# A change to a kernel

A Trainium2 kernel in raw Bass. Each change is traced through the code before it is run; then its result is given, and at the end why.

## The inputs

The reference program's inputs, by name, type and shape:

~~~text
x: float32 [128, 32, 128]
ctx_1024: float32 [128, 257, 128]
mask_BxSxS2_ik1: int32 [128, 32, 257]
L0_xattn_Wq: float32 [128, 128]
L0_xattn_bq: float32 [128]
L0_xattn_Wk: float32 [128, 128]
L0_xattn_bk: float32 [128]
L0_xattn_Wv: float32 [128, 128]
L0_xattn_bv: float32 [128]
L0_xattn_Wo: float32 [128, 128]
L0_xattn_bo: float32 [128]
L0_attn_w_q: float32 [128, 128]
L0_attn_w_k: float32 [128, 32]
L0_attn_w_v: float32 [128, 32]
L0_attn_w_o: float32 [128, 128]
L0_ffn_Wg: float32 [128, 8]
L0_ffn_W1: float32 [8, 128, 256]
L0_ffn_W2: float32 [8, 256, 128]
~~~

## The kernel

This version passes the check below. Parts that the changes do not touch are left out, as marked.

~~~python
from contextlib import ExitStack
import numpy as np
import concourse.bass as bass
from concourse import mybir
F32 = mybir.dt.float32
I32 = mybir.dt.int32
F32R = mybir.dt.float32r
BF16 = mybir.dt.bfloat16
ALU = mybir.AluOpType
ACT = mybir.ActivationFunctionType
AX_X = mybir.AxisListType.X
P = 128
# ... lines 13 to 16 left out
BIG = float(2.0 ** 100)
EPS = 1e-5
DENSE = 16
SORTED = 16
SLOTS = (SORTED * P + 8 * (P - 1)) // P
ROW = 2 * P + 2
NOWHERE = 1 << 16
def shape_constants(B, S):
    c = np.arange(P)
    one = np.float32
    out = {}
    out["ident"] = np.eye(P, dtype=one)
    out["headmask"] = (((c % 32) // HD)[:, None] == np.arange(4)[None, :]).astype(one)
    f = (c % HD) % 4
    inv = (1.0 / np.float32(10000.0) ** (np.arange(4, dtype=one) * 2.0 / HD)).astype(one)
    ang = (np.arange(S, dtype=one)[None, :] * inv[f][:, None]).astype(one)
    sign = np.where(c % HD < 4, -1.0, 1.0).astype(one)[:, None]
    out["rope"] = np.concatenate([np.cos(ang), np.sin(ang) * sign], axis=1).astype(one)
    e, t = c % 8, c // 8
    same = e[:, None] == e[None, :]
    out["same_expert"] = same.astype(one)
    out["earlier_tile"] = (same & (t[:, None] < t[None, :])).astype(one)
    head = c // HD
    out["head16"] = (head[:, None] == np.arange(16)[None, :]).astype(one)
    out["same_query"] = (c[:, None] % SQ == c[None, :] % SQ).astype(one)
    i, k = np.arange(SORTED), np.arange(SLOTS)
    reset = np.broadcast_to((np.arange(8 * SORTED) % SORTED != 0), (P, 8 * SORTED))
# ... lines 44 to 50 stand in the diff
_CONSTS = ["ident", "headmask", "rope", "same_expert", "earlier_tile", "rank", "head16", "same_query", "sorting"]
def perceiver_block(nc, x, ctx_in, mask, Wq, bq, Wk, bk, Wv, bv, Wo, bo,
                    w_q, w_k, w_v, w_o, Wg, W1, W2,
                    c_ident, c_head, c_rope, c_same, c_earlier, c_rank, c_head16, c_query, c_sort, out):
    NB, S, D = x.shape
    S2 = ctx_in.shape[1]
    T = NB * S
    NT = T // P
    KC = (S2 - 1) // P
    E, F = Wg.shape[1], W1.shape[2]
    FC = F // P
    CAP = max(1, T // E)
    assert (D, S, NB % BT, S2 - KC * P, E) == (P, SQ, 0, 1, 8)
    SCALE = 1.0 / float(np.sqrt(np.float32(HD)))
    HALVES = NT // 16
    NP = NB // 2
    KEYS = KC * P
    LATE = DENSE // 4
    assert NT == DENSE + SORTED and E * SORTED == P
    with ExitStack() as ctx:
        def sb(name, shape, dt=F32):
            return ctx.enter_context(nc.sbuf_tensor(name, shape, dt))
# ... lines 73 to 77 left out
        psum = [banks01[0][:, :], banks01[1][:, :]] + [EB[:, k, :] for k in range(NG)] \
# ... lines 79 to 82 left out
        same = sb("same", [P, P])
# ... lines 84 to 102 left out
        wqk = sb("wqk", [P, 4, P])
        wg_s = sb("wg_s", [P, E])
        X = sb("X", [P, NT, P])
        QT = sb("QT", [P, T])
        OT = sb("OT", [P, T])
        stats = sb("stats", [P, NT, 6])
        mv = sb("mv", [P, NT, 2])
        std = sb("std", [P, NT])
        rstd = sb("rstd", [P, NT])
        shift = sb("shift", [P, NT])
        STAT = sb("STAT", [P, NT, BT, 2, NG])
        ML = sb("ML", [P, NT], I32)
        MLB = sb("MLB", [P, NT])
        VL = sb("VL", [P, P])
        xn = sb("xn", [P, 2, 4, P])
        xg = sb("xg", [P, 2, 512])
        XV = sb("XV", [P, 4, 2, P])
        xt = XV[:, :, 0, :]
        KB = sb("KB", [P, 4, BT, NG, SQ])
# ... lines 122 to 133 stand in the diff
        KLT = sbc("KLT", [P, NB])
        KLB = sbc("KLB", [P, NB, 16])
        DIFF = sbc("DIFF", [P, 2, 4, NT, NG])
        MIN = sbc("MIN", [P, 4, NT, NG])
        TOTAL = sbc("TOTAL", [P, 4, NT, NG])
        COEF = sbc("COEF", [P, 2, NT, 4 * NG])
        VLT = sbc("VLT", [P, NT, P])
        OC = sbc("OC", [P, 2, BT * P])
        CX = sbc("CX", [P, 4, 2, KEYS // 32, 32])
        MK = sbc("MK", [P, 4, 2, KEYS], I32)
        MZ = sbc("MZ", [P, 4, 2, KEYS], BF16)
        CT = sbc("CT", [P, 2, 2 * KEYS])
        KS = sbc("KS", [P, 2, 2 * KEYS])
        VT = sbc("VT", [P, 4, 2 * KEYS])
        QB = sbc("QB", [P, 2, BT, 4, SQ])
        PR = sbc("PR", [P, BT, NG, KEYS])
        PT = sbc("PT", [P, 2, 2, NG, KEYS])
        cross.close()
        W1H = sb("W1H", [P, E, F], F32R)
# ... lines 153 to 155 left out
        PAY = sb("PAY", [P, SORTED, ROW])
        QKR = sb("QKR", [P, 4, 2, P])
# ... lines 158 to 167 left out
        XSL = sb("XSL", [P, SLOTS - SORTED, ROW])
        GROUPS = [0, 1, 4, 8, 12, 16, SLOTS]
        def row(t):
            return PAY[:, t, :] if t < SORTED else XSL[:, t - SORTED, :]
# ... lines 172 to 180 left out
        HST = xg[:, :, :].rearrange("p a c -> p (a c)")[:, 0:3 * F].rearrange("p (t f) -> p t f", t=3)
        CNT, CUM, FULL = (xt[:, k, :].rearrange("p (e i) -> p e i", e=E) for k in range(3))
        TILES = sb("TILES", [P, 3, E])
        SLOTF = sb("SLOTF", [P, SORTED])
        SLOT = sb("SLOT", [P, SORTED], I32)
        PAST = sb("PAST", [1, SLOTS, E])
        OWNF = sb("OWNF", [1, SLOTS])
        OWN = sb("OWN", [1, SLOTS], I32)
        SPREAD = TQ
        RTO = xg
        OTP = SX
        ELAST = DIFF[:, 1, :, :, :]
        CLAST = xt[:, 0, :]
        CLT = xt[:, 1, :]
        v_last = nc.dram_tensor("v_last", (NB, P), F32, kind="Internal").ap()
        rows_in = nc.dram_tensor("rows_in", (SLOTS * P, ROW), F32, kind="Internal").ap()
        assert NB == P
        PRB = sb("PRB", [P, NT, E])
        rmx = sb("rmx", [P, NT])
# ... lines 200 to 208 stand in the diff
        KEY = sb("KEY", [P, NT, E])
        RT = sb("RT", [P, NT, E])
        any_ = sb("any_", [P, NT])
        GATE = sb("GATE", [P, NT, E])
        HT = [[TQ[:, FC * k + j, :, :].rearrange("p w c -> p (w c)") for j in range(FC)] for k in range(2)]
        KEPT = [[OT[:, e * 512:(e + 1) * 512] for e in range(E)],
                [(KB if e < 4 else QD)[:, e % 4, :, :, :].rearrange("p b h q -> p (b h q)") for e in range(E)],
                [(SX if e < 4 else SP)[:, e % 4, :, :].rearrange("p b k -> p (b k)") for e in range(E)],
                [QT[:, e * 512:(e + 1) * 512] for e in range(E)]]
        NLX = 4
        ld_x = [sem(f"ld_x{j}") for j in range(NLX)]
        ld_q = sem("ld_q")
        ld_wx = sem("ld_wx")
        ld_s = sem("ld_s")
        ld_ffn = sem("ld_ffn")
        dve_c = sem("dve_c")
        n0_std = sem("n0_std")
        n0_rstd = sem("n0_rstd")
        n0_xn = sem("n0_xn")
# ... lines 228 to 327 left out
        t_pe = sem("t_pe")
        t_dve = sem("t_dve")
# ... lines 330 to 332 left out
        f_y = sem("f_y")
        f_keep = sem("f_keep")
        f_late = sem("f_late")
        fill_ok = sem("fill_ok")
        filled = sem("filled")
        pay_x = sem("pay_x")
        s_gate = sem("s_gate")
        s_slot = sem("s_slot")
        s_own = sem("s_own")
        sent = sem("sent")
        ld_w = sem("ld_w")
        ld_row = [sem(f"ld_row{k}") for k in range(len(GROUPS) - 1)]
        s_t = sem("s_t")
        s_xt = sem("s_xt")
        s_h = sem("s_h")
        s_g = sem("s_g")
        s_y = sem("s_y")
        s_f = sem("s_f")
        st_row = sem("st_row")
        st_out = sem("st_out")
# ... lines 353 to 359 stand in the diff
        def pair(i, r):
            return 4 * i + r, r % 4, 2 * i + r // 2
        def step_range(eng, step):
            for p in range(8):
                step(p // 4, p % 4)
            with eng.Fori(2, NP // 4 - 1) as i:
                for r in range(4):
                    step(i, r)
            for p in range(NP - 4, NP):
                step(p // 4, p % 4)
        def static(t):
            return isinstance(t, int)
        def pipeline(eng, stages, n, width, lags):
            def step(t, j):
                for lag, body in stages:
                    if not isinstance(t, int) or 0 <= t - lag < n:
                        body(t - lag, (j - lag) % width)
            fill = width * ((lags + width - 1) // width + 1)
            for t in range(fill):
# ... lines 379 to 385 left out
        def mm(o, l, r, start=True, stop=True):
            return nc.tensor.matmul(o, l, r, start=start, stop=stop, skip_group_check=True)
# ... lines 388 to 391 left out
        small_s = [(sw_q, w_q), (sw_k, w_k), (sw_v, w_v), (same, c_same), (earlier, c_earlier),
                   (rank, c_rank), (wg_s, Wg), (sort_c, c_sort)]
# ... lines 394 to 397 left out
        def _(sp):
# ... lines 399 to 403 left out
            def load_pair(p, k, first):
# ... lines 405 to 414 left out
                for e in range(2):
                    sp.dma_start(MK[:, k, e, :], mask[bass.ds(2 * p + e, 1), :, 0:KEYS]
                                 .broadcast_to([4, SQ, KEYS])).then_inc(ld_mask[k], 16)
# ... lines 418 to 428 left out
            for b in range(BT):
                sp.dma_start(VLT[b * SQ:(b + 1) * SQ, :, :],
                             v_last.rearrange("(i b a) c -> b a i c", b=BT, a=1)[b].broadcast_to([SQ, NT, P]))\
                    .then_inc(ld_vl, 16)
            sp.wait_ge(fill_ok, 2)
            sp.dma_start(rows_in.rearrange("(k p) c -> p k c", p=P),
                         fill[:, :].rearrange("p (a c) -> p a c", a=1).broadcast_to([P, SLOTS, ROW]))\
# ... lines 436 to 445 left out
            own = [sp.value_load(OWN[0:1, t:t + 1], min_val=0, max_val=E - 1) for t in range(SLOTS)]
            sp.wait_ge(f_late, 4 * (E + E // 2))
            for t in range(SLOTS):
                sp.dma_start(expert_w1(t), W1[bass.ds(own[t], 1), :, :].rearrange("a c f -> c (a f)")).then_inc(ld_w, 16)
            sp.wait_ge(sent, 16 * SORTED)
            for k, (a, z) in enumerate(zip(GROUPS, GROUPS[1:])):
                dst = PAY[:, a:z, :] if a < SORTED else XSL[:, a - SORTED:z - SORTED, :]
# ... lines 453 to 457 left out
            sp.wait_ge(st_row, 16 * SLOTS)
        @block.scalar
        def _(act):
# ... lines 461 to 463 left out
            for j, bvec in enumerate((bq, bk, bv)):
# ... lines 465 to 500 left out
            def exponents(i, r, g):
                p, k, t = pair(i, r)
                act.wait_ge(dve_min, 4 * p + (g + 1))
                for e in range(2):
                    b = 2 * (k % 2) + e
                    nc.scalar.activation(PR[:, b, g, :], EB[:, g, e * KEYS:(e + 1) * KEYS], ACT.Exp,
                                         bias=STAT[:, bass.ds(t, 1), b, 1, g:g + 1].rearrange("p a g -> p (a g)"),
                                         scale=-1.0,
                                         accum_out=STAT[:, bass.ds(t, 1), b, 0, g:g + 1]
# ... lines 510 to 528 left out
            def spread(u, j):
# ... lines 530 to 532 left out
                nc.scalar.activation(SPREAD[:, j, :, :].rearrange("p i (h d) -> p (i h) d", d=HD),
                                     COEF[:, 0, 4 * u:4 * u + 4, :].rearrange("p i (h a) -> p (i h) a", a=1)
                                     .broadcast_to([P, 64, HD]), ACT.Copy).then_inc(act_spread, 1)
# ... lines 536 to 580 left out
            def own_keys(t, j):
                act.wait_ge(a_qk, t + 1)
                wait_reuse(act, a_s, t - 3)
                for g in range(NG):
                    rows = slice(g * 32, g * 32 + 32)
                    last = nc.scalar.activation(KB[rows, j, :, g, :],
                                                QKR[rows, j, 1, :].rearrange("p (b k) -> p b k", b=BT), ACT.Copy)
# ... lines 588 to 607 left out
            def gelu(i, e):
                u = i * E + e
                for j in range(FC):
                    act.wait_ge(f_h, u * FC + (j + 1))
                    if j == 0 and not (isinstance(u, int) and u < 2):
                        act.wait_ge(f_y, u - 1)
                    nc.scalar.activation(HT[e % 2][j], psum[2 * (e % 2) + j][:, :], ACT.Gelu)\
                        .then_inc(f_g, 1)
            def keep(i, e):
                act.wait_ge(f_y, i * E + e + 1)
# ... lines 618 to 631 left out
            for t in range(SLOTS + 1):
                if t < SLOTS:
# ... lines 634 to 637 left out
        def _(pool):
# ... lines 639 to 642 left out
            nc.gpsimd.memset(fill[:, ROW - 1:ROW].bitcast(I32), NOWHERE).then_inc(fill_ok, 1)
# ... lines 644 to 647 left out
            nc.gpsimd.tensor_scalar(SEL_Q[:, :], query[:, :], BIG, None, ALU.mult).then_inc(sel_ok, 1)
            def queries_by_head(t, k, first):
                if not first:
                    pool.wait_ge(pe_s, 2 * t - 2)
                nc.gpsimd.tensor_tensor(
                    QB[:, k, :, :, :],
                    QT[:, bass.ds(t * P, P)].rearrange("p (b a q) -> p b a q", b=BT, a=1).broadcast_to([P, BT, 4, SQ]),
                    headmask[:, :].rearrange("p (a h c) -> p a h c", a=1, c=1).broadcast_to([P, BT, 4, SQ]),
                    ALU.mult).then_inc(pool_q, 1)
            def masked_keys(k):
                nc.gpsimd.tensor_scalar(MZ[:, k, :, :], MK[:, k, :, :], 0.0, None, ALU.is_equal).then_inc(pool_m, 1)
            def keep_own(t, k):
                pool.wait_ge(ev_o, 2 * t + 2)
                own = OC[:, k, :].rearrange("p (b h q) -> p b h q", b=BT, h=4)
                nc.gpsimd.tensor_tensor(
                    own, own, headmask[:, :].rearrange("p (a h c) -> p a h c", a=1, c=1).broadcast_to([P, BT, 4, SQ]),
                    ALU.mult).then_inc(pool_c, 1)
                pool.wait_ge(pool_c, 2 * t + 1)
                nc.gpsimd.tensor_tensor(own[:, :, 0:2], own[:, :, 0:2], own[:, :, 2:4], ALU.add).then_inc(pool_c, 1)
                pool.wait_ge(pool_c, 2 * t + 2)
                nc.gpsimd.tensor_tensor(OT[:, bass.ds(t * P, P)].rearrange("p (b q) -> p b q", b=BT),
                                        own[:, :, 0], own[:, :, 1], ALU.add).then_inc(pool_o, 1)
# ... lines 670 to 681 left out
            nc.gpsimd.tensor_tensor(X[:, :, :], X[:, :, :],
                                    BROW[:, :].rearrange("p (a c) -> p a c", a=1).broadcast_to([P, NT, P]),
                                    ALU.add).then_inc(x_biased, 1)
# ... lines 685 to 687 left out
            nc.gpsimd.tensor_tensor(
                KLB[:, :, :], KLT[:, :].rearrange("p (n a) -> p n a", a=1).broadcast_to([P, NB, 16]),
                head16[:, :].rearrange("p (a h) -> p a h", a=1).broadcast_to([P, NB, 16]), ALU.mult)\
                .then_inc(klb_ok, 1)
            pool.wait_ge(ld_ml, 16)
            nc.gpsimd.tensor_scalar(MLB[:, :], ML[:, :], 0.0, BIG, ALU.is_equal, ALU.mult).then_inc(mlb_ok, 1)
# ... lines 694 to 698 left out
            def coefficients(c):
                cs = slice(8 * c, 8 * c + 8)
                pool.wait_ge(m_inv, c + 1)
                for w in range(2):
                    nc.gpsimd.tensor_tensor(COEF[:, w, cs, :].rearrange("p i (g k) -> p k i g", g=NG),
                                            DIFF[:, w, :, cs, :], TOTAL[:, :, cs, :], ALU.mult).then_inc(m_coef, 1)
            def last_values(u, j):
# ... lines 706 to 708 left out
                nc.gpsimd.tensor_tensor(SPREAD[:, 2 + j, :, :].rearrange("p i (h d) -> p (i h) d", d=HD),
                                        VLT[:, 4 * u:4 * u + 4, :].rearrange("p i (h d) -> p (i h) d", d=HD),
                                        COEF[:, 1, 4 * u:4 * u + 4, :].rearrange("p i (h a) -> p (i h) a", a=1)
                                        .broadcast_to([P, 64, HD]), ALU.mult).then_inc(pool_clv, 1)
            def weigh_out(u, j):
                pool.wait_ge(act_r, u + 1)
                wait_reuse(pool, dve_otn, u - 1)
                nc.gpsimd.tensor_tensor(OTP[:, j, :, :].rearrange("p n k -> p (n k)"), OT[:, u * 512:(u + 1) * 512],
                                        RTO[:, j, :], ALU.mult).then_inc(pool_t1, 1)
# ... lines 718 to 728 left out
            def rotate(t, j):
                pool.wait_ge(a_tq, 2 * t + 2)
                wait_reuse(pool, a_s, t - 3)
                nc.gpsimd.tensor_tensor(QKR[:, j, :, :], TQ[:, j, 0::2, :], TQ[:, j, 1::2, :], ALU.add)\
                    .then_inc(a_qk, 1)
            def spread_queries(t, j):
                pool.wait_ge(a_qk, t + 1)
                nc.gpsimd.tensor_tensor(
                    QD[:, j, :, :, :],
                    QKR[:, j, 0, :].rearrange("p (b a q) -> p b a q", b=BT, a=1).broadcast_to([P, BT, 4, SQ]),
                    headmask[:, :].rearrange("p (a h c) -> p a h c", a=1, c=1).broadcast_to([P, BT, 4, SQ]),
                    ALU.mult).then_inc(a_qd, 1)
            def normalise_probs(t, j):
                pool.wait_ge(a_inv, t + 1)
                nc.gpsimd.tensor_tensor(
                    SX[:, j, :, :], SX[:, j, :, :],
                    sinv[:, j, :].rearrange("p (n a) -> p n a", a=1).broadcast_to([P, 16, SQ]),
                    ALU.mult).then_inc(a_pn, 1)
# ... lines 747 to 756 left out
            nc.gpsimd.tensor_copy(PAY[:, :, ROW - 1].bitcast(I32), token_s).then_inc(pay_x, 1)
# ... lines 758 to 762 left out
            for i in range(SORTED):
                nc.gpsimd.indirect_dma_start(rows_in[:, :], bass.IndirectOffsetOnAxis(SLOT[:, i:i + 1], 0),
                                             PAY[:, i, :], None).then_inc(sent, 16)
            for t in range(SLOTS):
                pool.wait_ge(ld_row[group_of(t)], 16)
                pool.wait_ge(s_f, t + 1)
                nc.gpsimd.indirect_dma_start(
                    out.rearrange("b s d -> (b s) d"),
                    bass.IndirectOffsetOnAxis(row(t)[:, ROW - 1:ROW].bitcast(I32), 0),
                    row_out(t), None, bounds_check=T - 1, oob_is_err=False).then_inc(st_row, 16)
        @block.tensor
        def _(pe):
# ... lines 775 to 777 left out
            mm(psum[4][0:1, 0:P], bias[:, 2:3], wo_s[:, :]).then_inc(brow_pe, 1)
            pe.wait_ge(ones_ok, 1)
            pe.wait_ge(brow_ok, 1)
            mm(psum[5][:, 0:P], ones1[0:1, :], brow[0:1, :]).then_inc(brow_all, 1)
# ... lines 782 to 787 left out
            def queries(u, h):
                pe.wait_ge(n0_xt, u + 1)
                wait_reuse(pe, n0_qt, u - 1)
                mm(psum[2 + h][:, :], wq_s[:, :], xg[:, h, :]).then_inc(n0_q, 1)
            pipeline(pe, [(0, turn_norm), (1, queries)], NT // 4, 2, 2)
            def keys(i, r):
# ... lines 794 to 796 left out
                mm(psum[0], wk_s[:, :], CT[:, k % 2, :]).then_inc(pe_k, 1)
            def values(i, r):
# ... lines 799 to 803 left out
                for c in range(2 * KC):
                    last = mm(psum[6][:, c * P:(c + 1) * P], CT[:, k % 2, c * P:(c + 1) * P], wv_s[:, :])
                last.then_inc(pe_v, 1)
            def energies(i, r):
# ... lines 808 to 810 left out
                for g in range(NG):
                    rows = slice(32 * g, 32 * g + 32)
                    mm(EB[:, g, :], SEL_Q[rows, :], MZ[rows, k, :, :].rearrange("p e k -> p (e k)"), stop=False)
# ... lines 814 to 816 left out
                for e in range(2):
                    for g in range(NG):
                        rows = slice(32 * g, 32 * g + 32)
                        cols = slice(e * KEYS, (e + 1) * KEYS)
                        last = mm(EB[:, g, cols],
# ... lines 822 to 835 left out
            def attend(i, r):
# ... lines 837 to 840 left out
                for e in range(2):
                    b = 2 * (k % 2) + e
                    for j in range(KC):
                        for g in range(NG):
                            c = (e * KC + j) * P + 32 * g
                            last = mm(psum[6][32 * g:32 * g + 32, b * P:(b + 1) * P], VT[:, k, c:c + 32],
                                      PT[:, k % 2, e, g, j * P:(j + 1) * P], start=(j == 0), stop=(j == KC - 1))
                    last.then_inc(pe_o, 1)
            def last_energies():
                pe.wait_ge(klb_ok, 1)
                pe.wait_ge(ev_k, NP)
                for t in range(NT):
                    for b in range(BT):
                        n = t * BT + b
                        last = mm(psum[0][32 * b:32 * b + 32, 16 * t:16 * t + 16], QT[:, n * SQ:(n + 1) * SQ],
# ... lines 856 to 879 left out
            mm(psum[4][:, 0:P], CLT, wv_s[:, :]).then_inc(pe_vl, 1)
            mm(psum[5][:, 0:P], wk_s[:, :], CLT).then_inc(pe_kl, 1)
# ... lines 882 to 890 left out
            for k in range(4):
                for b in range(BT):
                    last = mm(psum[2 + k][32 * b:32 * b + 32, 0:NT * 2 * NG],
# ... lines 894 to 913 left out
            def out_project(u, j):
                pe.wait_ge(dve_otn, u + 1)
                wait_reuse(pe, dve_x1, u - 1)
                for i in range(4):
                    last = mm(psum[2 + j][:, i * P:(i + 1) * P],
# ... lines 919 to 933 left out
            def project(t, j):
                pe.wait_ge(a_xt, t + 1)
                wait_reuse(pe, a_tq, 2 * t - 2)
                for w in range(4):
                    last = mm(psum[2 + j % 2][:, w * P:(w + 1) * P], wqk[:, w, :], xt[:, j, :])
                last.then_inc(a_p, 1)
            def self_values(t, j):
                wait_reuse(pe, a_xt, t + 1)
                for b in range(BT):
                    for g in range(NG):
                        last = mm(psum[0][32 * g:32 * g + 32, P + 32 * b:P + 32 * b + 32],
                                  xt[:, j, b * SQ:(b + 1) * SQ], sw_vg[:, g, :])
                last.then_inc(a_v, 1)
            def scores(t, j):
# ... lines 948 to 950 left out
                for b in range(BT):
                    last = mm(psum[4 + j % 2][:, b * P:(b + 1) * P],
# ... lines 953 to 962 left out
            def weigh_values(t, j):
# ... lines 964 to 966 left out
                for b in range(BT):
                    for g in range(4):
                        last = mm(psum[7][32 * g:32 * g + 32, b * SQ:(b + 1) * SQ],
# ... lines 970 to 972 left out
            def project_out(t, j):
                pe.wait_ge(a_so, t + 1)
                mm(psum[7][:, P:2 * P], SO[:, j, :], sw_o[:, :]).then_inc(a_wo, 1)
# ... lines 976 to 979 left out
                wait_reuse(pe, r_xt, u - 1)
                wait_reuse(pe, r_xh, min(u - 1, LATE))
                for j in range(4):
                    pe.wait_ge(r_xn, 4 * u + (j + 1))
                    t = 4 * u + j
                    last = tr(psum[h][:, j * P:(j + 1) * P], PAY[:, t - DENSE, 0:P] if t >= DENSE else xn[:, h, j, :])
                last.then_inc(r_tr, 1)
            def logits(u, h):
                pe.wait_ge(r_xt, u + 1)
                wait_reuse(pe, r_cp, u - 1)
                for j in range(4):
                    last = mm(psum[2 + h][:, j * E:(j + 1) * E], xg[:, h, j * P:(j + 1) * P], wg_s[:, :])
                last.then_inc(r_lg, 1)
            for u in range(NT // 4 + 1):
                if u < NT // 4:
                    turn_router(u, u % 2)
                if u:
                    logits(u - 1, (u - 1) % 2)
            pe.wait_ge(ld_ffn, 32)
# ... lines 999 to 1005 stand in the diff
                        pe.wait_ge(f_g, (u - 2) * FC + (j + 1))
                    for k, (w_part, x_part) in enumerate(((W1H, XL), (W1L, XH), (W1H, XH))):
# ... lines 1008 to 1014 stand in the diff
                    pe.wait_ge(f_keep, u - 1)
                for t in range(4):
# ... lines 1017 to 1024 stand in the diff
                    for a in range(HALVES):
# ... lines 1026 to 1032 stand in the diff
                            last = mm(psum[7][:, a:a + 1], earlier[:, :] if c == a else same[:, :],
                                      tot[:, c:c + 1], start=(c == 0), stop=(c == a))
                elif k == nb + 3:
                    for a in range(HALVES):
                        last = tr(psum[6][:, a * P:(a + 1) * P], GT[:, a, :])
                else:
                    own = KEY[:, DENSE:NT, :].rearrange("p i e -> p (i e)")
                    mm(psum[7][:, 0:P], ones_s, own)
# ... lines 1041 to 1060 stand in the diff
            def turn_rows(t):
                pe.wait_ge(ld_row[group_of(t)], 16)
                if t < 2:
                    pe.wait_ge(s_slot, 1)
                wait_reuse(pe, s_xt, t - 1)
                tr(psum[6 + t % 2][:, 0:P], row(t)[:, 0:P]).then_inc(s_t, 1)
            def hidden_rows(t):
                pe.wait_ge(s_xt, t + 1)
                if t < 4:
                    pe.wait_ge(ld_w, 16 * SLOTS)
                    pe.wait_ge(f_g, LATE * E * FC)
                wait_reuse(pe, s_g, t - 3)
                for j in range(FC):
                    last = mm(psum[t % 4][:, j * P:(j + 1) * P],
                              expert_w1(t)[:, j * P:(j + 1) * P], XST[:, t % 3, :])
                last.then_inc(s_h, 1)
            def expand_rows(t):
                pe.wait_ge(s_g, t + 1)
                if t < 2:
                    pe.wait_ge(f_keep, LATE * E)
                wait_reuse(pe, s_f, t - 1)
                for j in range(FC):
                    last = mm(psum[4 + t % 2][:, 0:P], HST[:, t % 3, j * P:(j + 1) * P],
# ... lines 1084 to 1086 left out
            for t in range(SLOTS + 2):
                if t < SLOTS:
                    turn_rows(t)
                if 0 <= t - 1 < SLOTS:
# ... lines 1091 to 1094 left out
        def _(dve):
            V = nc.vector
            chain = [0]
            def link(ins):
                chain[0] += 1
                ins.then_inc(dve_c, 1)
                dve.wait_ge(dve_c, chain[0])
            def moments_to_rstd(st_sem, rs_sem, count=1, tiles=slice(0, NT), done=None):
                me, mo = stats[:, tiles, 1], stats[:, tiles, 4]
                V.tensor_tensor(mv[:, tiles, 0], me, mo, ALU.add).then_inc(dve_c, 1)
                V.tensor_tensor(mv[:, tiles, 1], me, mo, ALU.subtract).then_inc(dve_c, 1)
                V.tensor_tensor(std[:, tiles], stats[:, tiles, 2], stats[:, tiles, 5], ALU.add).then_inc(dve_c, 1)
                chain[0] += 3
                dve.wait_ge(dve_c, chain[0])
                V.tensor_tensor(mv[:, tiles, 1], mv[:, tiles, 1], mv[:, tiles, 1], ALU.mult).then_inc(dve_c, 1)
                V.tensor_scalar(std[:, tiles], std[:, tiles], 1.0 / D, EPS, ALU.mult, ALU.add).then_inc(dve_c, 1)
                V.tensor_scalar(mv[:, tiles, 0], mv[:, tiles, 0], 0.5, None, ALU.mult).then_inc(dve_c, 1)
                chain[0] += 3
                dve.wait_ge(dve_c, chain[0])
                V.scalar_tensor_tensor(std[:, tiles], mv[:, tiles, 1], 0.25, std[:, tiles], ALU.mult, ALU.add).then_inc(st_sem, 1)
                dve.wait_ge(rs_sem, count)
                link(V.reciprocal(rstd[:, tiles], std[:, tiles]))
                if done is not None:
                    V.scalar_tensor_tensor(shift[:, tiles], mv[:, tiles, 0], -1.0, rstd[:, tiles], ALU.mult, ALU.mult)\
                        .then_inc(done, 1)
            def normalise(dst, src, tile):
# ... lines 1121 to 1127 stand in the diff
                for j in range(4):
                    t = u * 4 + j
                    normalise(xn[:, h, j, :], X[:, t, :], t).then_inc(n0_xn, 1)
            for q in range(NLX):
                dve.wait_ge(ld_x[q], 16)
                with dve.Fori(q * TX // 4, (q + 1) * TX // 4) as i:
                    for j in range(4):
                        V.bn_stats(stats[:, bass.ds(i * 4 + j, 1), :].rearrange("p a s -> p (a s)"),
                                   X[:, bass.ds(i * 4 + j, 1), :].rearrange("p a c -> p (a c)"))\
                            .then_inc(dve_st1, 1)
                dve.wait_ge(dve_st1, (q + 1) * TX)
                moments_to_rstd(n0_std, n0_rstd, q + 1, slice(q * TX, (q + 1) * TX))
                if q == 1:
                    dve.wait_ge(brow_all, 1)
                    V.tensor_copy(BROW[:, :], psum[5][:, 0:P]).then_inc(brow_sp, 1)
                    dve.wait_ge(pe_clt, 1)
                    V.tensor_copy(CLT, psum[6][:, 0:P]).then_inc(dve_clt, 1)
                if q == 0:
                    dve.wait_ge(ld_q, N_Q)
                    V.tensor_scalar(qbias[:, :], bias[:, 0:1], -SCALE, None, ALU.mult).then_inc(n0_bias, 1)
                    dve.wait_ge(brow_pe, 1)
                    V.tensor_tensor(brow[:, :], brow[:, :], psum[4][0:1, 0:P], ALU.add).then_inc(brow_ok, 1)
# ... lines 1150 to 1155 stand in the diff
            qv = sw_q[:, :].rearrange("p (h a f) -> p h a f", h=NG * 4, a=2)
            kv = sw_k[:, :].rearrange("p (k g a f) -> p k g a f", k=NG, g=1, a=2)
            for a in range(2):
                for w, s in ((0, a), (1, 1 - a)):
                    V.tensor_copy(wqk[:, w, :].rearrange("p (h a f) -> p h a f", h=NG * 4, a=2)[:, :, a, :],
                                  qv[:, :, s, :])
                    last = V.tensor_copy(
                        wqk[:, 2 + w, :].rearrange("p (k g a f) -> p k g a f", k=NG, g=4, a=2)[:, :, :, a, :],
                        kv[:, :, :, s, :].broadcast_to([P, NG, 4, 4]))
            last.then_inc(wqk_ok, 1)
            def key_minimum(i, r, g):
                p, k, t = pair(i, r)
                b = 2 * (k % 2)
                if g == 0:
                    dve.wait_ge(pe_s, p + 1)
                V.tensor_reduce(STAT[:, bass.ds(t, 1), b:b + 2, 1, g:g + 1].rearrange("p a b g -> p (a b g)"),
                                EB[:, g, :].rearrange("p (e k) -> p e k", e=2), AX_X, ALU.min).then_inc(dve_min, 1)
            def evac_out(i, r):
                q, k, t = pair(i, r)
# ... lines 1175 to 1217 left out
            V.tensor_scalar(KLT[:, :], psum[5][:, 0:P], bias[:, 1:2], None, ALU.add).then_inc(klt_ok, 1)
# ... lines 1219 to 1225 left out
            for k in range(4):
                V.tensor_tensor(ELAST[:, k, :, :],
                                psum[0].rearrange("p (i g k) -> p k i g", i=NT, g=NG)[:, k],
                                MLB[:, :].rearrange("p (i a) -> p i a", a=1).broadcast_to([P, NT, NG]),
                                ALU.add).then_inc(dve_c, 1)
            chain[0] += 4
            dve.wait_ge(dve_c, chain[0])
            dve.wait_ge(pe_stat, 1)
            for k in range(4):
                V.tensor_tensor(MIN[:, k, :, :], stat[:, k, :, 1, :], ELAST[:, k, :, :], ALU.min).then_inc(dve_c, 1)
            chain[0] += 4
            dve.wait_ge(dve_c, chain[0])
# ... lines 1238 to 1243 left out
            for k in range(4):
                V.tensor_tensor(TOTAL[:, k, :, :], DIFF[:, 0, k, :, :], stat[:, k, :, 0, :], ALU.mult)\
                    .then_inc(dve_c, 1)
            chain[0] += 4
            dve.wait_ge(dve_c, chain[0])
            link(V.tensor_tensor(TOTAL[:, :, :, :], TOTAL[:, :, :, :], DIFF[:, 1, :, :, :], ALU.add))
# ... lines 1250 to 1253 left out
            def add_last(u, j):
# ... lines 1255 to 1257 left out
                V.tensor_tensor(OTP[:, 2 + j, :, :].rearrange("p n k -> p (n k)"),
                                OTP[:, j, :, :].rearrange("p n k -> p (n k)"), psum[j], ALU.add).then_inc(dve_otn, 1)
            def cross_residual(u, j):
                dve.wait_ge(pe_x1, u + 1)
                xi = X[:, 4 * u:4 * u + 4, :].rearrange("p i c -> p (i c)")
                V.tensor_tensor(xi, xi, psum[2 + j], ALU.add).then_inc(dve_x1, 1)
# ... lines 1264 to 1279 left out
            def rotary(t, j):
                dve.wait_ge(a_p, t + 1)
                wait_reuse(dve, a_qk, t - 3)
                for w in range(2):
                    V.tensor_tensor(
# ... lines 1285 to 1287 left out
                        .broadcast_to([P, 2, BT, SQ]), ALU.mult).then_inc(a_tq, 1)
            def shift_scores(t, j):
# ... lines 1290 to 1294 left out
                V.tensor_tensor(SX[:, j, :, :], psum[4 + j % 2][:, :].rearrange("p (n k) -> p n k", n=16),
                                smx[:, j, :].rearrange("p (n a) -> p n a", a=1).broadcast_to([P, 16, SQ]),
                                ALU.subtract).then_inc(a_sx, 1)
            def sum_probs(t, j):
                dve.wait_ge(a_ex, t + 1)
                V.tensor_reduce(ssum[:, j, :], SX[:, j, :, :], AX_X, ALU.add).then_inc(a_sum, 1)
# ... lines 1301 to 1303 left out
            def residual(t, j):
                dve.wait_ge(a_wo, t + 1)
                xi = X[:, bass.ds(t, 1), :].rearrange("p a c -> p (a c)")
                V.tensor_tensor(xi, xi, psum[7][:, P:2 * P], ALU.add).then_inc(a_x2, 1)
# ... lines 1308 to 1317 left out
                for j in range(4):
                    t = u * 4 + j
                    normalise(PAY[:, t - DENSE, 0:P] if t >= DENSE else xn[:, h, j, :], X[:, t, :], t).then_inc(r_xn, 1)
            def keep_logits(u, h):
                dve.wait_ge(r_lg, u + 1)
                V.tensor_copy(PRB[:, u * 4:(u + 1) * 4, :].rearrange("p i e -> p (i e)"),
                              psum[2 + h][:, 0:4 * E]).then_inc(r_cp, 1)
            for u in range(NT // 4 + 2):
                if u < NT // 4:
                    norm_router(u, u % 2)
                if u >= 2:
                    keep_logits(u - 2, u % 2)
            dve.wait_ge(r_cp, NT // 4)
            def over_experts(v):
                return v.rearrange("p (i a) -> p i a", a=1).broadcast_to([P, NT, E])
            link(V.tensor_reduce(rmx[:, :], PRB[:, :, :], AX_X, ALU.max))
            V.tensor_tensor(PRB[:, :, :], PRB[:, :, :], over_experts(rmx[:, :]), ALU.subtract).then_inc(t_act, 1)
            dve.wait_ge(t_exp, 1)
            link(V.tensor_reduce(rmx[:, :], PRB[:, :, :], AX_X, ALU.add))
            link(V.reciprocal(any_[:, :], rmx[:, :]))
# ... lines 1338 to 1361 stand in the diff
                link(V.tensor_scalar(EQ[:, a, :], PRT[:, a, :], thf, 0.0, ALU.is_equal, ALU.add,
                                     accum_out=tot[:, a:a + 1]))
            V.memset(cmpf, 0.0).then_inc(t_dve, 1)
            dve.wait_ge(t_pe, 3 + nb)
            link(V.tensor_copy(need[:, 1:2], need[:, 0:1]))
            link(V.tensor_tensor(need[:, :], need[:, :], psum[7][:, 0:HALVES], ALU.subtract))
            for a in range(HALVES):
                link(V.tensor_tensor_scan(PFX[:, a, :], EQ[:, a, :], zero_row[:, :], 0.0, ALU.add, ALU.add))
                link(V.tensor_scalar(PFX[:, a, :], PFX[:, a, :], need[:, a:a + 1], None, ALU.is_le))
            link(V.tensor_tensor(PFX[:, :, :], PFX[:, :, :], EQ[:, :, :], ALU.mult))
            V.tensor_tensor(GT[:, :, :], GT[:, :, :], PFX[:, :, :], ALU.add).then_inc(t_dve, 1)
            dve.wait_ge(t_pe, 4 + nb)
            link(V.tensor_copy(SEL[:, :, :].rearrange("p i e -> p (i e)"), psum[6][:, 0:HALVES * P]))
            def choose(a, z):
                part = slice(a, z)
                n = z - a
                def over(v):
                    return v[:, part].rearrange("p (i a) -> p i a", a=1).broadcast_to([P, n, E])
                by_rank = rank[:, :].rearrange("p (a e) -> p a e", a=1).broadcast_to([P, n, E])
                key, sel, prb, rt = KEY[:, part, :], SEL[:, part, :], PRB[:, part, :], RT[:, part, :]
                link(V.tensor_tensor(rt, prb, sel, ALU.mult))
                link(V.scalar_tensor_tensor(key, sel, -1.0, rt, ALU.add, ALU.add))
                link(V.tensor_reduce(any_[:, part], key, AX_X, ALU.max))
                link(V.tensor_scalar(rmx[:, part], any_[:, part], 0.0, None, ALU.is_lt))
                link(V.copy_predicated(key, over(rmx).bitcast(I32), prb))
                link(V.tensor_reduce(any_[:, part], key, AX_X, ALU.max))
                link(V.tensor_tensor(key, key, over(any_), ALU.is_equal))
                link(V.tensor_tensor(key, key, by_rank, ALU.mult))
                link(V.tensor_reduce(rmx[:, part], key, AX_X, ALU.max))
                return V.tensor_tensor(key, by_rank, over(rmx), ALU.is_equal)
            def gates(a, z):
                return V.tensor_tensor(GATE[:, a:z, :], KEY[:, a:z, :], PRB[:, a:z, :], ALU.mult)
            choose(DENSE, NT).then_inc(t_dve, 1)
            dve.wait_ge(t_dve, nb + 5)
            link(gates(DENSE, NT))
            def add(i, e, outputs, done):
                for t in range(4):
                    xi = X[:, bass.ds(i * 4 + t, 1), :].rearrange("p a c -> p (a c)")
                    V.scalar_tensor_tensor(xi, outputs[:, t * P:(t + 1) * P],
                                           GATE[:, bass.ds(i * 4 + t, 1), e], xi, ALU.mult, ALU.add)\
                        .then_inc(done, 1)
            V.tensor_reduce(PAY[:, :, 2 * P], GATE[:, DENSE:NT, :], AX_X, ALU.max).then_inc(s_gate, 1)
            dve.wait_ge(t_pe, 5 + nb)
# ... lines 1405 to 1408 left out
            def over_tiles(v):
                return v.rearrange("p (e a) -> p e a", a=1).broadcast_to([P, E, SORTED])
            needed, upto, base = (TILES[:, k, :] for k in range(3))
            link(V.tensor_copy(CNT[:, :, :], counted))
            link(V.tensor_tensor_scan(flat(CUM[:, :, :]), reset_s, flat(CNT[:, :, :]), 0.0, ALU.mult, ALU.add))
            link(V.tensor_tensor(FULL[:, :, :], over_tiles(CUM[:, :, SORTED - 1]),
                                 start_s.rearrange("p (a i) -> p a i", a=1).broadcast_to([P, E, SORTED]), ALU.is_gt))
            link(V.tensor_reduce(needed, FULL[:, :, :], AX_X, ALU.add))
            link(V.tensor_tensor_scan(upto, needed, zero_row[:, 0:E], 0.0, ALU.add, ALU.add))
            link(V.tensor_tensor(base, upto, needed, ALU.subtract))
            link(V.tensor_tensor(CUM[:, :, :], CUM[:, :, :], CNT[:, :, :], ALU.subtract))
            link(V.tensor_tensor(CUM[:, :, :], CUM[:, :, :], earlier_rows, ALU.add))
            link(V.scalar_tensor_tensor(CUM[:, :, :], over_tiles(base), float(P), CUM[:, :, :], ALU.mult, ALU.add))
            link(V.tensor_tensor(CUM[:, :, :], CUM[:, :, :], KEY[:, DENSE:NT, :].rearrange("p i e -> p e i"), ALU.mult))
            link(V.tensor_reduce(SLOTF[:, :], CUM[:, :, :].rearrange("p e i -> p i e"), AX_X, ALU.add))
            V.tensor_copy(SLOT[:, :], SLOTF[:, :]).then_inc(s_slot, 1)
            link(V.tensor_tensor(PAST[:, :, :], upto[0:1].rearrange("p (a e) -> p a e", a=1).broadcast_to([1, SLOTS, E]),
                                 tile_s[0:1].rearrange("p (t a) -> p t a", a=1).broadcast_to([1, SLOTS, E]), ALU.is_le))
            link(V.tensor_reduce(OWNF[:, :], PAST[:, :, :], AX_X, ALU.add))
            V.tensor_scalar(OWN[:, :], OWNF[:, :], float(E - 1), None, ALU.min).then_inc(s_own, 1)
# ... lines 1429 to 1431 left out
            def add_kept(i, e):
# ... lines 1433 to 1435 left out
                add(i, e, KEPT[i][e], f_late)
            def add_rows(t):
                dve.wait_ge(s_y, t + 1)
                V.scalar_tensor_tensor(row_out(t), psum[4 + t % 2][:, 0:P], row(t)[:, 2 * P:2 * P + 1],
                                       row(t)[:, P:2 * P], ALU.mult, ALU.add).then_inc(s_f, 1)
# ... lines 1441 to 1444 left out
            for t in range(SLOTS):
# ... lines 1446 to 1451 left out
def kernel(**inputs):
# ... lines 1453 to 1456 left out
    for name in _INS:
        a = np.ascontiguousarray(inputs[name])
        arrays["in_" + name] = a
        args.append(nc.dram_tensor("in_" + name, a.shape, mybir.dt.from_np(a.dtype), kind="ExternalInput").ap())
    B, S, D = inputs["x"].shape
    table = shape_constants(B, S)
    for name in _CONSTS:
        a = np.ascontiguousarray(table[name])
# ... lines 1465 to 1470 left out
~~~

## The check

Each version is built for the chip and then run in the instruction-level simulator with its race detector on. The run must end, and the outputs must be finite and agree with the reference within bounds. A version can fail by a data race, a semaphore race, a deadlock, NaN or inf, wrong values, a read of memory that it has not written, or a refusal by the build. The simulator fills memory that was never written with NaN and refuses most reads of bytes that still belong to an earlier tile.

## Change 1, to the kernel above

~~~diff
--- before.py
+++ after.py
@@ -44,7 +44,9 @@
     starts = np.broadcast_to(P * i, (P, SORTED))
     tiles = np.broadcast_to(k, (P, SLOTS))
     token = (DENSE + i)[None, :] * P + c[:, None]
-    out["sorting"] = np.concatenate([c[:, None] < c[None, :], np.ones((P, P)), reset, starts, tiles, token],
+    digit = np.concatenate([np.arange(1, 4) * 4 ** r for r in range(14, -1, -1)])
+    digit = np.broadcast_to(digit, (P, digit.size))
+    out["sorting"] = np.concatenate([c[:, None] < c[None, :], np.ones((P, P)), reset, starts, tiles, token, digit],
                                     axis=1).astype(one)
     out["rank"] = np.broadcast_to(8.0 - np.arange(8), (P, 8)).astype(one).copy()
     return out
@@ -122,12 +124,13 @@
         zero_row = sb("zero_row", [P, P])
         warm = sb("warm", [1, 1])
         thr = sb("thr", [P, 1], I32)
-        sort_c = sb("sort_c", [P, 3 * P + 2 * SORTED + SLOTS])
+        sort_c = sb("sort_c", [P, 3 * P + 2 * SORTED + SLOTS + 45])
         fill = sb("fill", [P, ROW])
         before_s, ones_s, reset_s = (sort_c[:, k * P:(k + 1) * P] for k in range(3))
         start_s = sort_c[:, 3 * P:3 * P + SORTED]
         tile_s = sort_c[:, 3 * P + SORTED:3 * P + SORTED + SLOTS]
-        token_s = sort_c[:, 3 * P + SORTED + SLOTS:]
+        token_s = sort_c[:, 3 * P + SORTED + SLOTS:3 * P + 2 * SORTED + SLOTS]
+        digit_s = sort_c[:, 3 * P + 2 * SORTED + SLOTS:]
         cross = ExitStack()
         def sbc(name, shape, dt=F32):
             return cross.enter_context(nc.sbuf_tensor(name, shape, dt))
@@ -200,9 +203,13 @@
         PRT = sb("PRT", [P, HALVES, P])
         assert HALVES == 2
         cmp_, GT, EQ, PFX = (QKR[:, k, :, :] for k in range(4))
-        cnt = sb("cnt", [P, 1])
-        thr_next = sb("thr_next", [P, 1], I32)
-        bit_off = sb("bit_off", [P, 1], I32)
+        cnt = sb("cnt", [P, 3])
+        trial = sb("trial", [P, 3], I32)
+        trial_next = sb("trial_next", [P, 3], I32)
+        digits = sb("digits", [P, 15, 3], I32)
+        above = sb("above", [P, 3])
+        digit = sb("digit", [P, 1])
+        digit_at = sb("digit_at", [P, 1], I32)
         tot = sb("tot", [P, 2])
         need = sb("need", [P, 2])
         SEL = sb("SEL", [P, NT, E])
@@ -353,7 +360,7 @@
         block = ctx.enter_context(nc.Block())
         x_tiles = x.rearrange("(i b) s d -> (b s) i d", b=BT)
         out_tiles = out.rearrange("(i b) s d -> (b s) i d", b=BT)
-        bits = list(range(29, -1, -1))
+        places = list(range(28, -1, -2))
         def wait_reuse(eng, s, v):
             if not (isinstance(v, int) and v <= 0):
                 eng.wait_ge(s, v)
@@ -999,7 +1006,7 @@
             pe.wait_ge(w1_l, 1)
             pe.wait_ge(r_xl, LATE)
             pe.wait_ge(r_cp, NT // 4)
-            def hidden(i, e):
+            def hidden(i, e, between):
                 u = i * E + e
                 for j in range(FC):
                     if not (isinstance(u, int) and u < 2):
@@ -1008,7 +1015,8 @@
                         last = mm(psum[2 * (e % 2) + j][:, :], w_part[:, e, j * P:(j + 1) * P],
                                   x_part[:, bass.ds(i * 512, 512)], start=(k == 0), stop=(k == 2))
                     last.then_inc(f_h, 1)
-            def expand(i, e):
+                    between()
+            def expand(i, e, between):
                 u = i * E + e
                 pe.wait_ge(f_g, u * FC + FC)
                 if not (isinstance(u, int) and u < 2):
@@ -1017,8 +1025,11 @@
                     for j in range(FC):
                         last = mm(psum[4 + e % 2][:, t * P:(t + 1) * P], HT[e % 2][j][:, t * P:(t + 1) * P],
                                   w2_s[:, e, j, :], start=(j == 0), stop=(j == FC - 1))
-                last.then_inc(f_y, 1)
-            nb = len(bits)
+                    if t == 3:
+                        last.then_inc(f_y, 1)
+                    if t % 2:
+                        between()
+            nb = len(places)
             def router_step(k):
                 pe.wait_ge(t_dve, k + 1)
                 if k == 0:
@@ -1026,7 +1037,7 @@
                         last = tr(psum[6][:, a * P:(a + 1) * P],
                                   PRB[:, a * 16:(a + 1) * 16, :].rearrange("p i e -> p (i e)"))
                 elif k <= nb + 1:
-                    last = mm(psum[7][:, 0:1], same[:, :], cnt[:, :])
+                    last = mm(psum[7][:, 0:3], same[:, :], cnt[:, :])
                 elif k == nb + 2:
                     for a in range(HALVES):
                         for c in range(a + 1):
@@ -1041,20 +1052,19 @@
                     last = mm(psum[7][:, P:2 * P], before_s, own)
                 last.then_inc(t_pe, 1)
             steps = nb + 4
-            k = 0
+            passed = [0]
+            def between():
+                passed[0] += 1
+                if passed[0] % 3 == 0 and passed[0] // 3 < steps:
+                    router_step(passed[0] // 3)
+            router_step(0)
             for u in range(LATE * E):
                 if u % E == 0:
-                    hidden(u // E, 0)
+                    hidden(u // E, 0, between)
                 if u % E + 1 < E:
-                    hidden(u // E, u % E + 1)
-                if k < steps:
-                    router_step(k)
-                    k += 1
-                expand(u // E, u % E)
-                if k < steps:
-                    router_step(k)
-                    k += 1
-                if u == 20:
+                    hidden(u // E, u % E + 1, between)
+                expand(u // E, u % E, between)
+                if u == 17:
                     router_step(steps)
             pe.wait_ge(s_own, 1)
             own = [pe.value_load(OWN[0:1, t:t + 1], min_val=0, max_val=E - 1) for t in range(SLOTS)]
@@ -1121,7 +1131,7 @@
                 return V.tensor_scalar(dst, src,
                                        mv[:, bass.ds(tile, 1), 0], rstd[:, bass.ds(tile, 1)],
                                        ALU.subtract, ALU.mult)
-            link(V.memset(thr[:, :], 1 << bits[0]))
+            link(V.memset(thr[:, :], 0))
             TX = NT // NLX
             def norm_queries(u, h):
                 wait_reuse(dve, n0_tr, u - 1)
@@ -1150,6 +1160,7 @@
                 for u in range(q * TX // 4, (q + 1) * TX // 4):
                     norm_queries(u, u % 2)
             dve.wait_ge(ld_s, N_S)
+            link(V.tensor_copy(digits[:, :, :].rearrange("p r k -> p (r k)"), digit_s))
             dve.wait_ge(zero_ok, 2)
             for g in range(NG):
                 V.tensor_copy(sw_vg[:, g, g * HD:(g + 1) * HD], sw_v[:, g * HD:(g + 1) * HD])
@@ -1338,24 +1349,29 @@
             V.tensor_tensor(PRB[:, :, :], PRB[:, :, :], over_experts(any_[:, :]), ALU.mult).then_inc(t_dve, 1)
             dve.wait_ge(t_pe, 1)
             link(V.tensor_copy(PRT[:, :, :].rearrange("p a t -> p (a t)"), psum[6][:, 0:HALVES * P]))
-            def bit_next(bit):
-                return (1 << bit) >> 1
             prt = PRT[:, :, :].rearrange("p a t -> p (a t)")
             cmpf = cmp_[:, :, :].rearrange("p a t -> p (a t)")
-            for k, bit in enumerate(bits):
-                V.tensor_scalar(cmpf, prt, thr[:, :].bitcast(F32), 0.0, ALU.is_ge, ALU.add,
-                                accum_out=cnt[:, :]).then_inc(t_dve, 1)
-                nxt = V.tensor_scalar(thr_next[:, :], thr[:, :], bit_next(bit), None, ALU.bitwise_xor)
-                nxt.then_inc(dve_c, 1)
-                chain[0] += 1
-                dve.wait_ge(t_pe, 2 + k)
-                link(V.tensor_scalar(bit_off[:, :], psum[7][:, 0:1], CAP - 0.5, float(1 << bit),
-                                     ALU.is_lt, ALU.mult))
-                link(V.tensor_tensor(thr[:, :], thr_next[:, :], bit_off[:, :], ALU.bitwise_xor))
-            nb = len(bits)
+            nb = len(places)
+            for r, place in enumerate(places):
+                now = digits[:, 0, :] if r == 0 else trial[:, :]
+                for k in range(3):
+                    last = V.tensor_scalar(QKR[:, k, :, :].rearrange("p a t -> p (a t)"), prt, now[:, k:k + 1].bitcast(F32), 0.0, ALU.is_ge, ALU.add,
+                                           accum_out=cnt[:, k:k + 1])
+                last.then_inc(t_dve, 1)
+                if r + 1 < nb:
+                    link(V.tensor_tensor(trial_next[:, :], thr[:, :].broadcast_to([P, 3]), digits[:, r + 1, :],
+                                         ALU.bitwise_xor))
+                dve.wait_ge(t_pe, 2 + r)
+                link(V.tensor_scalar(above[:, :], psum[7][:, 0:3], CAP - 0.5, 0.0, ALU.is_ge, ALU.add,
+                                     accum_out=digit[:, :]))
+                link(V.tensor_scalar(digit_at[:, :], digit[:, :], float(1 << place), None, ALU.mult))
+                if r + 1 < nb:
+                    link(V.tensor_tensor(trial[:, :], trial_next[:, :], digit_at[:, :].broadcast_to([P, 3]),
+                                         ALU.bitwise_xor))
+                link(V.tensor_tensor(thr[:, :], thr[:, :], digit_at[:, :], ALU.bitwise_xor))
             thf = thr[:, :].bitcast(F32)
             V.tensor_scalar(GT[:, :, :].rearrange("p a t -> p (a t)"), prt, thf, 0.0, ALU.is_gt, ALU.add,
-                            accum_out=cnt[:, :]).then_inc(t_dve, 1)
+                            accum_out=cnt[:, 0:1]).then_inc(t_dve, 1)
             dve.wait_ge(t_pe, 2 + nb)
             link(V.tensor_scalar(need[:, 0:1], psum[7][:, 0:1], -1.0, float(CAP), ALU.mult, ALU.add))
             for a in range(HALVES):
~~~

### Trace

1. Hunks in diff order.
 - `shape_constants`: 45 columns of `digit` appended to `sorting`.
 - SBUF: `sort_c` grows by 45; `token_s` gets an end; `digit_s` is new.
 - SBUF after `cross.close()`: `cnt` becomes [P,3]; new `trial`, `trial_next`, `digits` [P,15,3], `above`, `digit`, `digit_at`; `thr_next` and `bit_off` go.
 - `bits` (30) becomes `places` (15).
 - PE: `hidden`/`expand` take `between`; `router_step` multiplies three `cnt` columns into `psum[7][:, 0:3]`; steps are issued every third `between`, the last at u == 17.
 - DVE: `thr` starts at 0; `digits` is copied after `ld_s`; the search takes three comparisons a round, writing `QKR[:, 0..2]`; the GT count goes to `cnt[:, 0:1]`.

2. Constants. SLOTS = (2048+1016)//128 = 23. `sorting` is 384+16+23+16+45 columns, and `sort_c` is 3*128+32+23+45, equal. `token_s` spans 16 columns, `digit_s` 45 = 15*3. Row r holds {1,2,3}*4^(14-r); the largest, 3*2^28, is exact in fp32 and fits int32. `places` runs 28, 26, ..., 0, so row r matches `places[r]`.

3. Search arithmetic. Round 0 uses `digits[:, 0, :]` with `thr` = 0. `above` is 1 where the count is at least CAP-0.5; counts fall with k, so `digit` is the chosen base-4 digit. `digit_at` = digit * 2^place. `trial = trial_next ^ digit_at`, where `trial_next` holds old `thr` ^ row r+1, so it equals new `thr` ^ row r+1. A middle round, r = 7, place 14, uses row 8 = {1,2,3}<<12 for the next trial. Round 14 skips both trial lines. If `digits` holds its values, the result is the old one.

4. Ordering on DVE. Do the first two comparisons lack an increment that PE needs? Only the third carries `last.then_inc(t_dve, 1)`. The Trainium skill's page on TensorE says that the VectorE queue is strict FIFO, so the third instruction's completion follows the others'. `trial` is rewritten only after `dve.wait_ge(t_pe, 2 + r)`, which follows that increment. Every other intermediate value passes through `link`. Closed.

5. `QKR[:, 1]` and `QKR[:, 2]` are now written from round 0. Could attention still read them? The router needs X of every tile after `residual`, which waits for `a_wo`; that follows `scores`, whose operands come from `own_keys` and `spread_queries`. Those reads are finished. The later GT and EQ writes come after many `link`s.

6. Operand rules. `thr.broadcast_to([P, 3])`, `digits` and `digit_at` are int32 SBUF operands starting at partition 0, in one quadrant, under a bitwise op. `psum[7][:, 0:3]` is one PSUM input with fp32 SBUF outputs. The comparison's scalar is a [P,1] fp32 bitcast with an immediate, as before. Nothing illegal shows.

7. Counts. PRB gives `t_dve` 1; rounds give 2..16; GT 17; the cmpf memset 18; the GT add 19; `choose` 20 = nb+5. `router_step(k)` waits for k+1: step 16 waits for 17, step 19 for 20. `t_pe` reaches 17 = 2+nb after step 16, then 18, 19, 20. All match DVE's waits. In step 16 columns 1 and 2 of `cnt` are stale but written, and DVE then reads only `psum[7][:, 0:1]`.

8. PE schedule. FC is 2, since hidden units alternate between `psum[2*(e%2)+j]` pairs and `HT` takes FC*k+j from four rows of TQ. u = 0 makes 6 `between` calls, u = 1..6 four each (30), u = 7 two (32), u = 8 six (38), u = 9..12 four each (54). Step 18 is issued at call 54, in u = 12; step 19 comes at u = 17. Each step is issued once, in order.

9. Can PE block forever? `router_step(0)` now precedes every `hidden`. DVE needs `t_exp` before `t_dve` 1; ACT's place for that exponential is left out. Later DVE waits in the search are on `t_pe` and, through `link`, on DVE's own `dve_c`, so nothing printed closes a cycle.

10. Banks. Router steps write banks 6 and 7; hidden uses 0..3, expand 4 and 5. `between` falls after a stopped group in both functions, so no open accumulation is disturbed. Closed.

11. Who holds the bytes of `digits`? It is written at setup: `link(V.tensor_copy(digits..., digit_s))` directly after `dve.wait_ge(ld_s, N_S)`, before cross attention. It is read in the router search. But `digits = sb(...)` is allocated after `cross.close()`, while `thr`, `zero_row`, `fill` and `sort_c`, the other values set early, are allocated before `cross = ExitStack()`. Closing that stack frees the `sbc` tensors, so later `sb` tensors reuse their range.

12. Does the offset of `digits` fall inside the reused range? With KEYS = 256 (`EB[:, g, e*KEYS...]` fills a 512-column bank), the cross tensors in bytes per partition are: KLT 512, KLB 8192, DIFF 4096, MIN 2048, TOTAL 2048, COEF 4096, VLT 16384, OC 4096, CX 8192, MK 8192, MZ 4096, CT 4096, KS 4096, VT 8192, QB 4096, PR 16384, PT 16384; total 115200. PR covers about 82432 to 98816, PT 98816 to 115200.
 Printed tensors after the close and before `digits`: W1H 8192, PAY 16512, QKR 4096, XSL 7224, PRB 1024, PRT 1024 and small ones, about 39 KB. Allocations in the omitted lines decide the rest. TQ, QD, SX and SP at 8192 each, and W1L, `w2_s`, XL and XH at similar sizes, would bring it to roughly 105 to 110 KB. That is inside PT, though the sum is an estimate; past 115200 there would be no overlap.

13. What follows if it is inside? PR is written by ACT's `exponents` after `dve_min`, and PT feeds `attend` further down that chain. DVE increments `dve_min` after the linked copy of `digits`, so these overwrites are ordered: no race, but the table is lost. Unless the simulator refuses the read, the search then xors and compares with bit patterns of attention probabilities, differing per partition. In that case `thr` becomes arbitrary, and the chosen tokens and gates are wrong while finite. No line rewrites `digits` after cross attention.

14. Remaining: space. Growth before the cross stack is 180 bytes, and after it about 220; the total cannot be formed from the printed lines.

15. Weighing. The arithmetic, counts, banks and PE order hold. The one substantial fault is the lifetime of `digits`: filled before cross attention, in memory that cross attention appears to own. It would not show as a race, because the overwrites are ordered. A report of another tile's bytes is an alternative. A pass remains possible if the omitted allocations push `digits` beyond PT. The forecast is wrong values.

Verdict before the run: it gives wrong values (chance of passing: 30 in 100).

### Result

The version passed the check. It also gave the right result on a Trainium2 chip.

## Why change 1 passed

A near version failed with a data race:

~~~text
RaceCondition: Single-core race (core 0)
WRITE(QKR) without proper synchronization with prior op WRITE(QKR) which is DVE instruction #1146, but this WRITE is only synchronized with DVE instructions through #1145.
Prior Instruction I-8830 : DVE TensorScalarPtr wait:S[dve_c]>=61 out=[dt.float32@QKR_set:[[1024, 128], [1, 256]], dt.float32@cnt_set:[[3, 128], [1, 1]]] in=[dt.float32@PRT_set:[[256, 128], [1, 256]], dt.float32@digits_set:[[45, 128], [1, 1]], 0] op0=AluOpType.is_ge reverse0=False op1=AluOpType.add reverse1=False apply_transpose=False is_tensor_scalar_addr=False is_scalar_tensor_tensor=False is_tensor_tensor_scan=False negate_second_output=False 
[cut]
~~~

From that version to this one (the hunks that bear on the fault; 4 others are left out):

~~~diff
--- before.py
+++ after.py
@@ -1353,5 +1356,5 @@
                 now = digits[:, 0, :] if r == 0 else trial[:, :]
                 for k in range(3):
-                    last = V.tensor_scalar(cmpf, prt, now[:, k:k + 1].bitcast(F32), 0.0, ALU.is_ge, ALU.add,
+                    last = V.tensor_scalar(QKR[:, k, :, :].rearrange("p a t -> p (a t)"), prt, now[:, k:k + 1].bitcast(F32), 0.0, ALU.is_ge, ALU.add,
                                            accum_out=cnt[:, k:k + 1])
                 last.then_inc(t_dve, 1)
~~~

The riskiest place is the three comparisons of one round. They issue back to back on DVE with no wait among them, and only the third increments `t_dve`. The line that keeps them right is `V.tensor_scalar(QKR[:, k, :, :].rearrange("p a t -> p (a t)"), prt, ...)`: each comparison has its own 256-element row, as `accum_out=cnt[:, k:k + 1]` has its own column.

The near version wrote `cmpf`, row 0 of `QKR`, all three times. The message reports a WRITE(QKR) after DVE #1146 that is synchronized only through #1145. The printed prior op reads `digits_set`, so it belongs to round 0. The later op is cut; the pair is likely the first and second comparisons.

The deciding rule comes from the message: two DVE writes to the same bytes need a wait or an explicit drain between them even in program order. The Trainium skill calls VectorE's queue strict FIFO and says a held next op waits for the pipe to empty. Its measured stale cases are read-after-write, so whether the near version harms a chip is not run.

Between rounds, `dve.wait_ge(t_pe, 2 + r)` follows PE's wait on the third comparison's increment, so rows and columns may be reused. The kernel before the change had one comparison per round, protected by `dve.wait_ge(t_pe, 2 + k)`.

The trace in hindsight. Steps 11 to 13 and 15 led to the wrong forecast. Step 12 put `digits` "inside PT" from guessed sizes of omitted allocations, although it said those lines "decide the rest"; step 15 still ranked the loss of `digits` as the one substantial fault. The printed allocations did not establish an overlap, so it should have stayed an open risk. The passing run shows no harmful overwrite, but the address itself is not printed.

Step 4 is also wrong in saying "Every other intermediate value passes through `link`": the three comparison outputs do not. It used FIFO order only for the increment that PE meets, and never asked whether the three full-tile writes share bytes. Step 5 named `QKR[:, 1]` and `QKR[:, 2]` but tested them only against attention and the later GT and EQ writes, not against each other within a round. The index `k` in `QKR[:, k, :, :]`, with no wait inside `for k in range(3)`, showed what separates them. The recounts in steps 2, 7 and 8 hold.

To carry over. When one DVE instruction becomes several issued without a wait, check that each full-size output as well as each accumulator has its own bytes, even if nobody reads that output. An address estimate that depends on unseen allocations cannot carry the verdict.
